# A change to a kernel

A Trainium2 kernel in raw Bass. Each change is traced through the code before it is run; then its result is given, and at the end why.

## The inputs

From the reference program:

~~~python
kernel_name = 'mk_seq_postln_d1_jaxref_r8_6d6125'
~~~

The reference program's inputs, by name, type and shape:

~~~text
L0_attn_x: float32 [16, 512, 128]
L0_attn_w_qkv: float32 [384, 128]
L0_attn_w_proj: float32 [128, 128]
L0_attn_q_norm_w: float32 [8]
L0_attn_k_norm_w: float32 [8]
L0_ffn_w_q: float32 [2048, 128]
L0_ffn_keys: float32 [8, 32, 2, 128]
L0_ffn_expert_down: float32 [1024, 128]
L0_ffn_expert_up: float32 [1024, 128]
L0_ffn_norm_w: float32 [128]
~~~

## The kernel

This version passes the check below. Parts that the changes do not touch are left out, as marked.

~~~python
import concourse.bass as bass
from concourse import mybir
from contextlib import ExitStack
class Signal:
    def __init__(self, sem, per_batch, seed=0):
        self.sem, self.per_batch, self.seed = sem, per_batch, seed
    def value(self, b, n):
        assert self.seed + n >= 1 or (isinstance(b, int) and b * self.per_batch + self.seed + n >= 1)
        return b * self.per_batch + (self.seed + n)
def attention_then_peer_layer(nc, x, w_qkv, w_proj, q_norm_w, k_norm_w, w_q, keys, expert_down, expert_up,
                              norm_w, rope_table, out):
    fp32, bf16, fp16, u16, i32 = (
        mybir.dt.float32, mybir.dt.bfloat16, mybir.dt.float16, mybir.dt.uint16, mybir.dt.int32)
    ALU, ACT, AX = mybir.AluOpType, mybir.ActivationFunctionType, mybir.AxisListType
    P = 128
    BATCH, T, D = x.shape
    NT = T // P
    NH, HD = 16, 8
    NPAIR = NH // 2
# ... lines 20 to 22 left out
    NEXP = expert_down.shape[0]
    NHI = NEXP // P
# ... lines 25 to 30 left out
    UNITS = 5 * 2
    NG = NH // 4
    ctx = ExitStack()
    with ctx:
# ... lines 35 to 40 left out
        ident = sb("ident", [P, P], fp32)
        ident_b = sb("ident_b", [P, P], bf16)
        causal = sb("causal", [P, P], bf16)
        cand_no = sb("cand_no", [P, NCAND, TOPK], u16)
        wqkvT = sb("wqkvT", [P, 3 * D], fp32)
# ... lines 46 to 53 left out
        xa = sb("xa", [P, NT, D], fp32)
        xr = sb("xr", [P, NT, D], fp32)
        xT = sb("xT", [P, T], fp32)
# ... lines 57 to 63 left out
        stack = sb("stack", [P, 2, 2, NH, SLOTS, HD], bf16)
        qT = sb("qT", [P, NPAIR, T], bf16)
        kT = [sb("kT_even", [P, NPAIR, T], bf16), sb("kT_odd", [P, NPAIR, T], bf16)]
# ... lines 67 to 77 stand in the diff
        var = [sb("var1", [P, 2, NT], fp32), sb("var2", [P, 1, NT], fp32)]
        rs = [sb("rs1", [P, 2, NT], fp32), sb("rs2", [P, 1, NT], fp32)]
# ... lines 80 to 85 stand in the diff
        i12 = sb("i12", [P, 2, H, TOPK], fp16)
        candv = sb("candv", [P, 2, H, NCAND], fp32)
# ... lines 88 to 115 left out
        shift = qk_u[:, :, :, :, :].rearrange("p s t h d -> p (s t h d)").bitcast(bf16)\
            .rearrange("p (h c d) -> p h c d", h=NH, c=SLOTS)
        S = [pb("S0"), pb("S1")]
        OV = pb("OV")
# ... lines 120 to 126 stand in the diff
        ROOT_STEPS = 11
        def signal(name, per_batch, seed=0):
            return Signal(sem(name), per_batch, seed)
# ... lines 130 to 136 stand in the diff
        ms_done = signal("ms_done", 2)
        qroot = signal("qroot", 2 * (1 + ROOT_STEPS))
        qn_done = signal("qn_done", 2)
        rope_done = signal("rope_done", 8)
        rot_done = signal("rot_done", 4, 1)
# ... lines 142 to 144 left out
        stack_done = signal("stack_done", 2, 1)
        qT_done = signal("qT_done", NT)
        kT_done = signal("kT_done", NT)
        s_ready = signal("s_ready", NG * UNITS)
        exp_done = signal("exp_done", NG * UNITS, 2)
        pv_done = signal("pv_done", NG, 1)
        oT_done = signal("oT_done", NG, 1)
        rden_done = signal("rden_done", NG)
        o_done = signal("o_done", NG)
        oTn_done = signal("oTn_done", 1)
        ln1 = signal("ln1", 5 + ROOT_STEPS, 5 + ROOT_STEPS)
# ... lines 156 to 162 stand in the diff
        cand_done = signal("cand_done", NT, 1)
        fsel_done = signal("fsel_done", NT)
        top2_done = signal("top2_done", NT)
# ... lines 166 to 172 stand in the diff
        g_free = signal("g_free", 8, 2)
        r2_done = signal("r2_done", 1)
# ... lines 175 to 197 stand in the diff
        def number(uses, use):
            return [name for name, _ in uses].index(use)
        def wait_read(eng, b, uses, i):
            for s, n in uses[i][1]:
                eng.wait_ge(s.sem, s.value(b, n - s.per_batch if i < 0 else n))
        def a_filled(b, use):
# ... lines 204 to 209 stand in the diff
            return f_ready.value(b, number(F_USES, use) + 1)
        def wait_f_empty(eng, b, use):
            wait_read(eng, b, F_USES, number(F_USES, use) - 2)
# ... lines 213 to 216 left out
        def _(sp):
# ... lines 218 to 229 left out
            for dst, src in loads:
                sp.dma_start(dst, src).then_inc(w_loaded, 16)
            def load_xa(b):
                sp.dma_start(xa[:, :, :], x[b].rearrange("(t p) d -> p t d", p=P)).then_inc(xa_loaded.sem, 16)
            def load_xr(b):
                sp.dma_start(xr[:, :, :], x[b].rearrange("(t p) d -> p t d", p=P)).then_inc(xr_loaded.sem, 16)
            def store(b):
# ... lines 237 to 243 stand in the diff
                load_xr(b + 1)
            load_xa(0)
# ... lines 246 to 248 left out
            with sp.Fori(1, BATCH - 1) as b:
# ... lines 250 to 254 left out
            sp.wait_ge(out_stored.sem, out_stored.value(BATCH - 1, 16))
        @block.gpsimd
        def _(pool):
            pool.memset(ident[:, :], 0.0).then_inc(zero_done, 1)
            pool.memset(ident_b[:, :], 0.0).then_inc(zero_done, 1)
# ... lines 260 to 268 left out
            def rotate(b, half):
                pool.wait_ge(qn_done.sem, qn_done.value(b, half + 1))
                pool.wait_ge(stack_done.sem, stack_done.value(b, half))
                for i in range(2):
                    for dst, tab in ((qk_a, cosw), (qk_u, sinw)):
                        w = tab[:, 2 * half + i].unsqueeze(2).to_broadcast([P, 2, NH, HD])
                        pool.tensor_tensor(dst[:, :, i], qk_n[:, :, i], w, ALU.mult).then_inc(rope_done.sem, 1)
                pool.wait_ge(rope_done.sem, rope_done.value(b, 4 * half + 4))
                a, u, r = (x[:, :, :, :, :].rearrange("p s t h d -> p (s t h) d") for x in (qk_a, qk_u, qk_r))
                pool.tensor_tensor(r[:, :, 0:4], a[:, :, 0:4], u[:, :, 4:8], ALU.subtract).then_inc(rot_done.sem, 1)
                pool.tensor_tensor(r[:, :, 4:8], a[:, :, 4:8], u[:, :, 0:4], ALU.add).then_inc(rot_done.sem, 1)
            def split(b, half):
                st = stack[:, :, :, :, :, :].rearrange("p s t h c d -> p (s t h) c d")
                u, r = (x[:, :, :, :, :].rearrange("p s t h d -> p (s t h) d") for x in (qk_u, qk_r))
                pool.wait_ge(first_done.sem, first_done.value(b, half + 1))
                pool.tensor_tensor(u, r, st[:, :, 2, :], ALU.subtract).then_inc(rest_done.sem, 1)
                pool.wait_ge(second_done.sem, second_done.value(b, half + 1))
                pool.tensor_tensor(st[:, 0:32, 4, :], u[:, 0:32], st[:, 0:32, 5, :], ALU.subtract)
                pool.tensor_tensor(st[:, 32:64, 0, :], u[:, 32:64], st[:, 32:64, 5, :], ALU.subtract)\
                    .then_inc(stack_done.sem, 1)
            def candidates(b, t):
                pool.wait_ge(top1_done.sem, top1_done.value(b, t + 1))
                pool.wait_ge(cand_done.sem, cand_done.value(b, t))
# ... lines 292 to 307 left out
                last.then_inc(cand_done.sem, 1)
            def gather(b, t):
                pool.wait_ge(hotc_done.sem, hotc_done.value(b, t + 1))
                g = gat[:, t % 2]
                pool.tensor_tensor(g, g, cande[:, t % 2].unsqueeze(3).to_broadcast([P, H, NCAND, TOPK]), ALU.mult)\
                    .then_inc(gat_done.sem, 1)
# ... lines 314 to 341 stand in the diff
            def normed(b):
                act.wait_ge(f_ready.sem, f_filled(b, "xn"))
                bank = bank_f("xn")
                act.activation(xn[:, :], bank[:, :], ACT.Copy, scale=normw[:, 0:1]).then_inc(xn_done.sem, 1)
            def similarities(b, t):
                act.wait_ge(f_ready.sem, f_filled(b, f"sims{t}"))
                act.wait_ge(top1_done.sem, top1_done.value(b, t - 1))
                bank = bank_f(f"sims{t}")
                act.activation(sims[:, t % 2].rearrange("p s h k -> p (s h k)"), bank[:, :], ACT.Copy)\
                    .then_inc(sims_done.sem, 1)
            def hidden(b, c):
                act.wait_ge(f_ready.sem, f_filled(b, f"hid{c}"))
# ... lines 354 to 365 stand in the diff
                r = qk_r[:, :, :, :, :].rearrange("p s t h d -> p (s t h) d").unsqueeze(2)\
                    .to_broadcast([P, 64, 3, HD])
                act.wait_ge(rot_done.sem, rot_done.value(b, 2 * half + 2))
                act.activation(st[:, 0:32, 0:3, :], r[:, 0:32], ACT.Copy)
                act.activation(st[:, 32:64, 2:5, :], r[:, 32:64], ACT.Copy).then_inc(first_done.sem, 1)
            def second_parts(b, half):
                st = stack[:, :, :, :, :, :].rearrange("p s t h c d -> p (s t h) c d")
                u = qk_u[:, :, :, :, :].rearrange("p s t h d -> p (s t h) d").unsqueeze(2)\
                    .to_broadcast([P, 64, 2, HD])
                act.wait_ge(rest_done.sem, rest_done.value(b, half + 1))
# ... lines 376 to 386 stand in the diff
                    n = g * UNITS + u
                    act.wait_ge(s_ready.sem, s_ready.value(b, n + 1))
                    h = 2 * (u // 5)
                    src = S[n % 2][:, :]
                    if u % 5 == 2:
                        dst = prob[:, h:h + 2, KC_AT[2]:KC_AT[2] + 256]
                        src = src.rearrange("p (h n) -> p h n", h=2)
# ... lines 394 to 396 left out
                    act.activation(dst, src, ACT.Exp, scale=SCALE).then_inc(exp_done.sem, 1)
            def attended(b, g):
# ... lines 399 to 432 stand in the diff
                    transposed(nxt, 3)
# ... lines 434 to 443 stand in the diff
            pe.wait_ge(const_done, 4)
            raw = ([wqkv_raw[:, g, :] for g in range(3)] + [wproj_raw] + [down_raw[:, g, :] for g in range(8)]
                   + [keys_raw[:, c, s, :] for s in range(2) for c in range(2)])
            for bank, quad in zip((S[0], S[1], OV, A), range(4)):
                for i in range(4):
                    last = nc.tensor.transpose(bank[:, i * P:(i + 1) * P], raw[4 * quad + i], ident[:, :])
# ... lines 450 to 457 left out
            pe.wait_ge(set_w, 1)
            pe.wait_ge(bound_steps, 5)
# ... lines 460 to 485 stand in the diff
                        n = t * NH + h
                        if n:
                            pe.wait_ge(peak_done.sem, peak_done.value(b, n))
                        nc.tensor.matmul(A[:, 0:keys_up_to], qT[:, h // 2, t * P:keys_up_to],
                                         kT[h % 2][:, h // 2, 0:keys_up_to], start=True, stop=False,
                                         skip_group_check=True)
                        nc.tensor.matmul(A[:, t * P:keys_up_to], causal[:, :], ident_b[:, :], start=False,
                                         stop=True, skip_group_check=True).then_inc(peak_ready.sem, 1)
                pe.wait_ge(peak_done.sem, peak_done.value(b, NT * NH))
                for t in range(NT):
                    pe.wait_ge(shift_steps.sem, shift_steps.value(b, 1 + 4 * (t + 1)))
                    if t:
# ... lines 498 to 504 stand in the diff
                if g == 0:
                    pe.wait_ge(kT_done.sem, kT_done.value(b, NT))
                for u in units:
                    n = g * UNITS + u
                    pe.wait_ge(exp_done.sem, exp_done.value(b, n - 1))
                    j = 2 * g + u // 5
                    bank = S[n % 2]
# ... lines 512 to 518 left out
            def attend(b, g):
                pe.wait_ge(exp_done.sem, exp_done.value(b, (g + 1) * UNITS))
                pe.wait_ge(oT_done.sem, oT_done.value(b, g))
                if g == 0:
                    pe.wait_ge(ln2.sem, ln2.value(b, 1 - 2 * ln2.per_batch))
                for kc in range(NT):
                    for i in range(4):
                        last = nc.tensor.matmul(
                            OV[32 * i:32 * i + HD + 1, kc * P:T], vp[:, kc, 4 * g + i, :],
                            prob[:, i, KC_AT[kc]:KC_AT[kc] + T - kc * P], start=(kc == 0), stop=(kc == NT - 1),
                            skip_group_check=True)
                last.then_inc(pv_done.sem, 1)
            def transpose_o(b, g):
                pe.wait_ge(oT_done.sem, oT_done.value(b, g + 1))
                wait_a_empty(pe, b, f"o{g}")
# ... lines 534 to 546 stand in the diff
                    last = nc.tensor.matmul(A[:, t * P:(t + 1) * P], oTn[:, t * P:(t + 1) * P], wprojT[:, :],
                                            start=True, stop=True)
                last.then_inc(a_ready.sem, 1)
# ... lines 550 to 555 stand in the diff
            def transpose_yi(b):
                bank = bank_f("xn")
                pe.wait_ge(yi_done.sem, yi_done.value(b, 1))
                wait_f_empty(pe, b, "xn")
# ... lines 560 to 566 stand in the diff
                    wait_f_empty(pe, b, f"hid{c}")
                    nc.tensor.matmul(bank[:, :], downT[:, c * P:(c + 1) * P], xn[:, :], start=True, stop=True)\
                        .then_inc(f_ready.sem, 1)
            def transpose_selection(b):
                bank = bank_f("sel")
                pe.wait_ge(esel_done.sem, esel_done.value(b, NT))
                wait_f_empty(pe, b, "sel")
                for pair in range(2):
                    two = slice(2 * pair, 2 * pair + 2)
                    nc.tensor.transpose(bank[:, pair * P:(pair + 1) * P],
                                        esel[:, two, :].rearrange("p t k -> p (t k)"), ident[:, :])
                    last = nc.tensor.transpose(bank[:, (2 + pair) * P:(3 + pair) * P],
                                               fsel[:, two].rearrange("p t h k -> p (t h k)"), ident[:, :])
                last.then_inc(f_ready.sem, 1)
            def weights(b, chunk):
                if chunk % 4 == 0:
                    pe.wait_ge(hot_done.sem, hot_done.value(b, 2 + chunk // 4))
                pe.wait_ge(g_free.sem, g_free.value(b, chunk - 1))
                pair, bank = chunk // 4, G[chunk % 2]
# ... lines 586 to 592 left out
            def expert_outputs(b):
                pe.wait_ge(g_free.sem, g_free.value(b, 8))
                pe.wait_ge(oT_done.sem, oT_done.value(b, NG if isinstance(b, int) and b == BATCH - 1 else 2 * NG))
                for t in range(NT):
                    for c in range(NHI):
                        last = nc.tensor.matmul(OV[:, t * P:(t + 1) * P], hid[:, c, t * P:(t + 1) * P],
                                                up[:, c, :], start=(c == 0), stop=(c == NHI - 1))
                last.then_inc(ffn_ready.sem, 1)
# ... lines 601 to 649 stand in the diff
                iteration(b, b - 1, b + 1)
            iteration(BATCH - 1, BATCH - 2, None)
            iteration(None, BATCH - 1, None)
        @block.vector
        def _(dve):
            for s in seeded:
# ... lines 656 to 687 left out
            dve.tensor_copy(wprojT[:, :], S[0][:, 3 * P:4 * P]).then_inc(set_ev, 1)
            dve.tensor_copy(downT[:, 0:512], S[1][:, :]).then_inc(set_ev, 1)
            dve.tensor_copy(downT[:, 512:1024], OV[:, :]).then_inc(set_ev, 1)
            dve.tensor_copy(keysT, A[:, :]).then_inc(set_ev, 1)
            dve.wait_ge(set_mm, 1)
            dve.tensor_copy(simW[:, :, :, :].rearrange("p s h k -> p (s h k)"), G[0][:, :]).then_inc(set_w, 1)
            def inverse_root(x, y, t, steps, b, n):
# ... lines 695 to 698 left out
                dve.tensor_scalar(yb, yb, -1.0, float(0x5F3759DF), ALU.mult, ALU.add).then_inc(steps.sem, 1)
                for k in range(n + 2, n + ROOT_STEPS, 3):
# ... lines 701 to 705 left out
                    dve.scalar_tensor_tensor(y, t, 1.5, y, ALU.add, ALU.mult).then_inc(steps.sem, 1)
            def normalise(b, half):
                n = half * (1 + ROOT_STEPS)
                groups = lambda a: a[:, :, :, :, :].rearrange("p s t h d -> p (s t h) d")
                dve.wait_ge(sq_done.sem, sq_done.value(b, 2 * half + 2))
                dve.tensor_reduce(qk_ms[:, :], groups(qk_a), AX.X, ALU.add).then_inc(ms_done.sem, 1)
                dve.wait_ge(ms_done.sem, ms_done.value(b, half + 1))
                dve.tensor_scalar(qk_ms[:, :], qk_ms[:, :], HD * RMS_EPS, None, ALU.add).then_inc(qroot.sem, 1)
                inverse_root(qk_ms[:, :], qk_rs[:, :], qk_t[:, :], qroot, b, n + 1)
                dve.wait_ge(qroot.sem, qroot.value(b, n + 1 + ROOT_STEPS))
                dve.tensor_tensor(groups(qk_n), groups(qk_n), qk_rs[:, :].unsqueeze(2).to_broadcast([P, 64, HD]),
                                  ALU.mult).then_inc(qn_done.sem, 1)
            def shift_by_maxima(b):
# ... lines 719 to 723 left out
                dve.wait_ge(peak_done.sem, peak_done.value(b, NT * NH))
                dve.wait_ge(stack_done.sem, stack_done.value(b, 2))
                dve.memset(shift, 0.0).then_inc(shift_steps.sem, 1)
                for t in range(NT):
# ... lines 728 to 738 left out
                    dve.tensor_tensor(third, peak_rest[:, t, :], second, ALU.subtract)\
# ... lines 740 to 746 stand in the diff
                dve.wait_ge(a_ready.sem, a_filled(b, f"o{g}"))
                heads = A[:, :].rearrange("p (t h c) -> p t h c", t=NT, h=4)
                dve.reciprocal(rden[:, :, :], heads[:, :, :, HD]).then_inc(rden_done.sem, 1)
                dve.wait_ge(rden_done.sem, rden_done.value(b, g + 1))
                dve.tensor_tensor(o[:, :, 4 * g:4 * g + 4, :], heads[:, :, :, 0:HD],
                                  rden[:, :, :].unsqueeze(3).to_broadcast([P, NT, 4, HD]), ALU.mult)\
                    .then_inc(o_done.sem, 1)
# ... lines 754 to 764 left out
            def norm1(b):
                dve.wait_ge(a_ready.sem, a_filled(b, "proj"))
                dve.wait_ge(xr_loaded.sem, xr_loaded.value(b, 16))
                dve.tensor_tensor(r1[:, :, :].rearrange("p t d -> p (t d)"), A[:, :],
                                  xr[:, :, :].rearrange("p t d -> p (t d)"), ALU.add).then_inc(ln1.sem, 1)
                moments(r1, 0, ln1, b)
                dve.tensor_scalar(var[0][:, 0, :], mv[0][:, :, 1], LN_EPS, None, ALU.add)
                dve.tensor_scalar(var[0][:, 1, :], mv[0][:, :, 1], 1.0 + RMS_EPS, RMS_EPS * LN_EPS,
                                  ALU.mult, ALU.add).then_inc(ln1.sem, 1)
                inverse_root(var[0][:, :, :], rs[0][:, :, :], rs_t[:, :, :], ln1, b, 4)
                dve.wait_ge(ln1.sem, ln1.value(b, 4 + ROOT_STEPS))
# ... lines 776 to 779 left out
            def norm1_rows(b):
# ... lines 781 to 783 left out
                last.then_inc(ln1.sem, 1)
            def norm2(b):
                dve.wait_ge(ffn_ready.sem, ffn_ready.value(b, 1))
                dve.wait_ge(out_stored.sem, out_stored.value(b, 0))
# ... lines 788 to 798 left out
            def top_keys(b, t):
# ... lines 800 to 811 left out
            def top_pairs(b, t):
# ... lines 813 to 827 left out
            def selected(b, t):
                dve.wait_ge(gat_done.sem, gat_done.value(b, 2 * t + 2))
                dve.tensor_reduce(esel[:, t, :].rearrange("p (h k) -> p h k", h=H),
                                  gat[:, t % 2, :, 0:10, :].rearrange("p h c k -> p h k c"), AX.X, ALU.add).then_inc(esel_done.sem, 1)
            def decode(b):
                bank = bank_f("sel")
# ... lines 834 to 838 left out
                dve.tensor_scalar(w0, w, 0.0, None, ALU.max).then_inc(dec.sem, 1)
                dve.wait_ge(dec.sem, dec.value(b, 1))
                dve.tensor_scalar(flat(elo[:, :, :]), flat(eint[:, :, :]), P - 1, None, ALU.bitwise_and)
                dve.tensor_scalar(flat(ehi[:, :, :]), flat(eint[:, :, :]), NEXP - P, None, ALU.bitwise_and)
                dve.scalar_tensor_tensor(flat(wrest[:, :, :]), w, 0.0, w0, ALU.max, ALU.subtract)\
                    .then_inc(dec.sem, 1)
                dve.wait_ge(dec.sem, dec.value(b, 2))
                dve.tensor_copy(w1, flat(wrest[:, :, :])).then_inc(dec.sem, 1)
                dve.wait_ge(dec.sem, dec.value(b, 3))
                dve.tensor_tensor(w2, flat(wrest[:, :, :]), w1, ALU.subtract).then_inc(dec.sem, 1)
            def one_hots(b, los):
                dve.wait_ge(dec.sem, dec.value(b, 4))
                for lo in los:
                    last = dve.tensor_scalar(onehot[:, lo, :, :], elo[:, :, :], float(lo), None, ALU.is_equal)
# ... lines 853 to 857 left out
            def weighted_one_hots(b, pair):
                dve.wait_ge(hot_done.sem, hot_done.value(b, 1))
                if pair == 1:
                    dve.wait_ge(g_ready.sem, g_ready.value(b, 4))
                for part in range(3):
                    for i in range(2):
                        rows = slice(64 * i, 64 * i + 64)
                        w = wpart[rows, part, pair, :].unsqueeze(1).to_broadcast([64, NHI, P])
                        last = dve.tensor_tensor(whot[rows, part, i], hot_hi[rows, :, pair * P:pair * P + P], w,
                                                 ALU.mult)
                last.then_inc(hot_done.sem, 1)
            def apply_weights(b, chunk):
                if chunk == 0:
                    dve.wait_ge(hid_done.sem, hid_done.value(b, NHI))
                dve.wait_ge(g_ready.sem, g_ready.value(b, chunk + 1))
                pair, t0 = chunk // 4, chunk % 4 * 32
                h = hid[:, :, :].rearrange("p c (a s t) -> p a s c t", a=2, s=2)[:, pair, :, :, t0:t0 + 32]
# ... lines 875 to 942 stand in the diff
                iteration(b, b - 1, b + 1)
            iteration(BATCH - 1, BATCH - 2, None)
            iteration(None, BATCH - 1, None)
# ... lines 946 to 965 left out
~~~

## The check

Each version is built for the chip and then run in the instruction-level simulator with its race detector on. The run must end, and the outputs must be finite and agree with the reference within bounds. A version can fail by a data race, a semaphore race, a deadlock, NaN or inf, wrong values, a read of memory that it has not written, or a refusal by the build. The simulator fills memory that was never written with NaN and refuses most reads of bytes that still belong to an earlier tile.

## Change 1, to the kernel above

~~~diff
--- before.py
+++ after.py
@@ -67,11 +67,9 @@
         vp = sb("vp", [P, NT, NH, HD + 1], fp32)
         prob = sb("prob", [P, 4, PCOLS], fp32)
         xn = sb("xn", [P, T], fp32)
-        oT = xn
         rden = sb("rden", [P, NT, 4], fp32)
         r2 = sb("r2", [P, NT, D], fp32)
         o = r2[:, :, :].rearrange("p t (h d) -> p t h d", h=NH)
-        oTn = xT
         r1 = xr
         stats = sb("stats", [P, NT, 6], fp32)
         mv = [sb("mv1", [P, NT, 2], fp32), sb("mv2", [P, NT, 2], fp32)]
@@ -80,6 +78,7 @@
         rs_t = sb("rs_t", [P, 2, NT], fp32)
         y = sb("y", [P, NT, D], fp32)
         yi = sb("yi", [P, NT, D], fp32)
+        oT = oTn = yi[:, :, :].rearrange("p t d -> p (t d)")
         sims = sb("sims", [P, 2, 2, H, NK], fp32)
         topv = sb("topv", [P, NT, 2, H, TOPK], fp32)
         topi = sb("topi", [P, NT, 2, H, TOPK], u16)
@@ -120,7 +119,8 @@
         A = pb("A")
         F = [pb("F0"), pb("F1")]
         G = [pb("G0"), pb("G1")]
-        A_b = A[:, :].bitcast(bf16).rearrange("p (j t) -> p j t", j=NPAIR)
+        def stacked(bank):
+            return bank[:, :].bitcast(bf16).rearrange("p (j t) -> p j t", j=NPAIR)
         w_loaded, const_done, zero_done = sem("w_loaded"), sem("const_done"), sem("zero_done")
         set_tr, set_ev, set_mm, set_w = sem("set_tr"), sem("set_ev"), sem("set_mm"), sem("set_w")
         waits_passed = sem("waits_passed")
@@ -130,7 +130,8 @@
         xa_loaded = signal("xa_loaded", 16)
         xr_loaded = signal("xr_loaded", 16)
         out_stored = signal("out_stored", 16, 32)
-        a_ready = signal("a_ready", 19)
+        a_ready = signal("a_ready", 6)
+        c_ready = signal("c_ready", 13)
         xT_done = signal("xT_done", 1)
         sq_done = signal("sq_done", NT)
         v_done = signal("v_done", NT)
@@ -156,7 +157,7 @@
         yi_done = signal("yi_done", 1)
         f_ready = signal("f_ready", 14)
         xn_done = signal("xn_done", 1)
-        sims_done = signal("sims_done", NT)
+        sims_done = signal("sims_done", NT, 1)
         topv_done = signal("topv_done", NT)
         top1_done = signal("top1_done", NT, 2)
         i12_done = signal("i12_done", NT)
@@ -166,7 +167,7 @@
         hotc_done = signal("hotc_done", NT)
         gat_done = signal("gat_done", 2 * NT)
         esel_done = signal("esel_done", NT)
-        hid_done = signal("hid_done", NHI, 1)
+        hid_done = signal("hid_done", NHI)
         dec = signal("dec", 4, 4)
         hot_done = signal("hot_done", 3)
         g_ready = signal("g_ready", 8)
@@ -175,23 +176,23 @@
         ffn_ready = signal("ffn_ready", 1)
         ln2 = signal("ln2", 4 + ROOT_STEPS, 2 * (4 + ROOT_STEPS))
         out_ready = signal("out_ready", 1)
-        seeded = [out_stored, hid_done, rot_done, stack_done, exp_done, pv_done, oT_done, ln1, dec, ln2, cand_done, top1_done, g_free]
+        seeded = [out_stored, sims_done, rot_done, stack_done, exp_done, pv_done, oT_done, ln1, dec, ln2, cand_done, top1_done, g_free]
         peak_ready = signal("peak_ready", NT * NH)
         peak_done = signal("peak_done", NT * NH)
         shift_steps = signal("shift_steps", 1 + 4 * NT)
         shift_turned = signal("shift_turned", NT)
         shift_added = signal("shift_added", NT)
         bound_steps = sem("bound_steps")
-        A_USES = [("xT", [(xT_done, 1)])]
-        for half in range(2):
-            A_USES += [(f"qkv{t}", [(v_done, t + 1)]) for t in (2 * half, 2 * half + 1)]
+        A_USES = [(f"o{g}", [(o_done, g + 1)]) for g in range(NG)]
+        A_USES += [("oTn", [(oTn_done, 1)]), ("proj", [(ln1, 1)])]
+        C_USES = [("xT", [(xT_done, 1)])]
+        C_USES += [(f"qkv{t}", [(v_done, t + 1)]) for t in range(NT)]
         for t in range(NT):
-            A_USES += [(f"Q{t}", [(qT_done, t + 1)]), (f"K{t}", [(kT_done, t + 1)])]
-        A_USES += [(f"o{g}", [(o_done, g + 1)]) for g in range(NG)]
-        A_USES += [("oTn", [(oTn_done, 1)]), ("proj", [(ln1, 1)])]
+            C_USES += [(f"Q{t}", [(qT_done, t + 1)]), (f"K{t}", [(kT_done, t + 1)])]
         F_USES = [("xn", [(xn_done, 1)])]
-        F_USES += [(f"sims{t}", [(sims_done, t + 1)]) for t in range(NT)]
+        F_USES += [(f"sims{t}", [(sims_done, t + 1)]) for t in (0, 1)]
         F_USES += [(f"hid{c}", [(hid_done, c + 1)]) for c in range(NHI)]
+        F_USES += [(f"sims{t}", [(sims_done, t + 1)]) for t in (2, 3)]
         F_USES += [("sel", [(dec, 2)])]
         def pass_wait(eng):
             eng.sem_inc(waits_passed, 1)
@@ -204,6 +205,16 @@
             return a_ready.value(b, number(A_USES, use) + 1)
         def wait_a_empty(eng, b, use):
             wait_read(eng, b, A_USES, number(A_USES, use) - 1)
+        def bank_c(use):
+            return S[number(C_USES, use) % 2]
+        def c_filled(b, use):
+            return c_ready.value(b, number(C_USES, use) + 1)
+        def wait_c_empty(eng, b, use):
+            i = number(C_USES, use) - 2
+            if i < 0:
+                eng.wait_ge(exp_done.sem, exp_done.value(b, 0))
+            else:
+                wait_read(eng, b, C_USES, i)
         def bank_f(use):
             return F[number(F_USES, use) % 2]
         def f_filled(b, use):
@@ -237,7 +248,7 @@
                 sp.wait_ge(out_ready.sem, out_ready.value(b, 1))
                 sp.dma_start(out[b].rearrange("(t p) d -> p t d", p=P), r2[:, :, :]).then_inc(out_stored.sem, 16)
             def next_xa(b):
-                sp.wait_ge(a_ready.sem, a_filled(b, "xT"))
+                sp.wait_ge(c_ready.sem, c_filled(b, "xT"))
                 load_xa(b + 1)
             def next_xr(b):
                 sp.wait_ge(ln1.sem, ln1.value(b, ln1.per_batch))
@@ -314,28 +325,26 @@
                 pool.wait_ge(gat_done.sem, gat_done.value(b, 2 * t + 1))
                 pool.tensor_tensor(g[:, :, 0:10], g[:, :, 0:10], g[:, :, 10:20], ALU.add)\
                     .then_inc(gat_done.sem, 1)
-            def iteration(b, nxt):
-                if b is not None:
-                    candidates(b, 0)
-                if nxt is not None:
-                    rotate(nxt, 0)
-                    split(nxt, 0)
-                if b is not None:
-                    candidates(b, 1)
-                    gather(b, 0)
-                    candidates(b, 2)
-                if nxt is not None:
-                    rotate(nxt, 1)
-                    split(nxt, 1)
-                if b is not None:
-                    gather(b, 1)
-                    candidates(b, 3)
-                    gather(b, 2)
-                    gather(b, 3)
-            iteration(None, 0)
-            with pool.Fori(0, BATCH - 1) as b:
-                iteration(b, b + 1)
-            iteration(BATCH - 1, None)
+            def iteration(b, late, nxt):
+                if late is not None:
+                    candidates(late, 0)
+                    candidates(late, 1)
+                    gather(late, 0)
+                    candidates(late, 2)
+                    gather(late, 1)
+                    candidates(late, 3)
+                    gather(late, 2)
+                    gather(late, 3)
+                if nxt is not None:
+                    for half in range(2):
+                        rotate(nxt, half)
+                        split(nxt, half)
+            iteration(None, None, 0)
+            iteration(0, None, 1)
+            with pool.Fori(1, BATCH - 1) as b:
+                iteration(b, b - 1, b + 1)
+            iteration(BATCH - 1, BATCH - 2, None)
+            iteration(None, BATCH - 1, None)
         @block.scalar
         def _(act):
             act.wait_ge(w_loaded, 160)
@@ -354,12 +363,13 @@
                 bank = bank_f(f"hid{c}")
                 act.activation(hid[:, c, :], bank[:, :], ACT.Gelu).then_inc(hid_done.sem, 1)
             def taken_qkv(b, t):
-                act.wait_ge(a_ready.sem, a_filled(b, f"qkv{t}"))
+                act.wait_ge(c_ready.sem, c_filled(b, f"qkv{t}"))
+                bank = bank_c(f"qkv{t}")
                 act.wait_ge(rot_done.sem, rot_done.value(b, t // 2 * 2))
-                sides = A[:, 0:2 * D].rearrange("p (s h d) -> p s h d", s=2, h=NH)
+                sides = bank[:, 0:2 * D].rearrange("p (s h d) -> p s h d", s=2, h=NH)
                 act.activation(qk_a[:, :, t % 2], sides, ACT.Square)
                 act.activation(qk_n[:, :, t % 2], sides, ACT.Copy).then_inc(sq_done.sem, 1)
-                act.activation(vp[:, t, :, 0:HD], A[:, 2 * D:3 * D].rearrange("p (h d) -> p h d", h=NH), ACT.Copy)\
+                act.activation(vp[:, t, :, 0:HD], bank[:, 2 * D:3 * D].rearrange("p (h d) -> p h d", h=NH), ACT.Copy)\
                     .then_inc(v_done.sem, 1)
             def first_parts(b, half):
                 st = stack[:, :, :, :, :, :].rearrange("p s t h c d -> p (s t h) c d")
@@ -376,11 +386,13 @@
                 act.activation(st[:, 0:32, 3:6:2, :], u[:, 0:32], ACT.Copy)
                 act.activation(st[:, 32:64, 1:6:4, :], u[:, 32:64], ACT.Copy).then_inc(second_done.sem, 1)
             def transposed(b, t):
-                act.wait_ge(a_ready.sem, a_filled(b, f"Q{t}"))
-                act.activation(qT[:, :, t * P:(t + 1) * P], A_b, ACT.Copy).then_inc(qT_done.sem, 1)
-                act.wait_ge(a_ready.sem, a_filled(b, f"K{t}"))
-                act.activation(kT[0][0:64, :, t * P:(t + 1) * P], A_b[0:64], ACT.Copy)
-                act.activation(kT[1][64:128, :, t * P:(t + 1) * P], A_b[64:128], ACT.Copy).then_inc(kT_done.sem, 1)
+                act.wait_ge(c_ready.sem, c_filled(b, f"Q{t}"))
+                act.activation(qT[:, :, t * P:(t + 1) * P], stacked(bank_c(f"Q{t}")), ACT.Copy)\
+                    .then_inc(qT_done.sem, 1)
+                act.wait_ge(c_ready.sem, c_filled(b, f"K{t}"))
+                src = stacked(bank_c(f"K{t}"))
+                act.activation(kT[0][0:64, :, t * P:(t + 1) * P], src[0:64], ACT.Copy)
+                act.activation(kT[1][64:128, :, t * P:(t + 1) * P], src[64:128], ACT.Copy).then_inc(kT_done.sem, 1)
             def exps(b, g):
                 act.wait_ge(pv_done.sem, pv_done.value(b, g))
                 for u in range(UNITS):
@@ -399,34 +411,36 @@
                 act.wait_ge(pv_done.sem, pv_done.value(b, g + 1))
                 if g:
                     act.wait_ge(a_ready.sem, a_filled(b, f"o{g - 1}"))
-                act.activation(oT[:, :], OV[:, :], ACT.Copy).then_inc(oT_done.sem, 1)
-            def iteration(b, nxt):
-                if b is not None:
-                    for g in range(NG):
+                act.activation(oT, OV[:, :], ACT.Copy).then_inc(oT_done.sem, 1)
+            def iteration(b, late, nxt):
+                for g in range(NG):
+                    if b is not None:
                         exps(b, g)
                         attended(b, g)
-                    act.wait_ge(a_ready.sem, a_filled(b, "oTn"))
-                    act.activation(oTn[:, :], A[:, :], ACT.Copy).then_inc(oTn_done.sem, 1)
-                    normed(b)
-                    similarities(b, 0)
-                    similarities(b, 1)
-                if nxt is not None:
-                    act.wait_ge(a_ready.sem, a_filled(nxt, "xT"))
-                    act.activation(xT[:, :], A[:, :], ACT.Copy).then_inc(xT_done.sem, 1)
+                    if late is not None and g < 2:
+                        similarities(late, 2 + g)
+                if nxt is not None:
+                    act.wait_ge(c_ready.sem, c_filled(nxt, "xT"))
+                    act.activation(xT[:, :], bank_c("xT")[:, :], ACT.Copy).then_inc(xT_done.sem, 1)
                     taken_qkv(nxt, 0)
                     taken_qkv(nxt, 1)
                 if b is not None:
-                    similarities(b, 2)
+                    act.wait_ge(a_ready.sem, a_filled(b, "oTn"))
+                    act.activation(oTn, A[:, :], ACT.Copy).then_inc(oTn_done.sem, 1)
                 if nxt is not None:
                     first_parts(nxt, 0)
                     taken_qkv(nxt, 2)
                     taken_qkv(nxt, 3)
                     second_parts(nxt, 0)
                 if b is not None:
-                    similarities(b, 3)
+                    normed(b)
                 if nxt is not None:
                     transposed(nxt, 0)
                     transposed(nxt, 1)
+                if b is not None:
+                    similarities(b, 0)
+                    similarities(b, 1)
+                if nxt is not None:
                     first_parts(nxt, 1)
                     second_parts(nxt, 1)
                     transposed(nxt, 2)
@@ -434,10 +448,12 @@
                 if b is not None:
                     for c in range(NHI):
                         hidden(b, c)
-            iteration(None, 0)
-            with act.Fori(0, BATCH - 1) as b:
-                iteration(b, b + 1)
-            iteration(BATCH - 1, None)
+            iteration(None, None, 0)
+            iteration(0, None, 1)
+            with act.Fori(1, BATCH - 1) as b:
+                iteration(b, b - 1, b + 1)
+            iteration(BATCH - 1, BATCH - 2, None)
+            iteration(None, BATCH - 1, None)
         @block.tensor
         def _(pe):
             pe.wait_ge(w_loaded, 160)
@@ -460,26 +476,27 @@
             far_scores = pe.value_load(far[0:1, 0:1], min_val=0, max_val=1)
             def transpose_x(b):
                 pe.wait_ge(xa_loaded.sem, xa_loaded.value(b, 16))
-                wait_a_empty(pe, b, "xT")
-                for t in range(NT):
-                    last = nc.tensor.transpose(A[:, t * P:(t + 1) * P], xa[:, t, :], ident[:, :])
-                last.then_inc(a_ready.sem, 1)
+                wait_c_empty(pe, b, "xT")
+                for t in range(NT):
+                    last = nc.tensor.transpose(bank_c("xT")[:, t * P:(t + 1) * P], xa[:, t, :], ident[:, :])
+                last.then_inc(c_ready.sem, 1)
             def project_qkv(b, t):
                 if t == 0:
                     pe.wait_ge(xT_done.sem, xT_done.value(b, 1))
-                wait_a_empty(pe, b, f"qkv{t}")
-                nc.tensor.matmul(A[:, 0:3 * D], xT[:, t * P:(t + 1) * P], wqkvT[:, :], start=True, stop=True)\
-                    .then_inc(a_ready.sem, 1)
+                wait_c_empty(pe, b, f"qkv{t}")
+                nc.tensor.matmul(bank_c(f"qkv{t}")[:, 0:3 * D], xT[:, t * P:(t + 1) * P], wqkvT[:, :], start=True, stop=True)\
+                    .then_inc(c_ready.sem, 1)
             def transpose_stack(b, t):
                 pe.wait_ge(stack_done.sem, stack_done.value(b, t // 2 + 1))
                 for side, use in enumerate("QK"):
-                    wait_a_empty(pe, b, f"{use}{t}")
+                    wait_c_empty(pe, b, f"{use}{t}")
                     st = stack[:, side, t % 2].rearrange("p (j h) s d -> p j (h s d)", h=2)
                     for j in range(NPAIR):
-                        last = nc.tensor.transpose(A_b[:, j, :], st[:, j, :], ident_b[:, :])
-                    last.then_inc(a_ready.sem, 1)
+                        last = nc.tensor.transpose(stacked(bank_c(f"{use}{t}"))[:, j, :], st[:, j, :], ident_b[:, :])
+                    last.then_inc(c_ready.sem, 1)
             def shift_by_maxima(b):
                 pe.wait_ge(kT_done.sem, kT_done.value(b, NT))
+                wait_a_empty(pe, b, "o0")
                 for t in range(NT):
                     keys_up_to = (t + 1) * P
                     for h in range(NH):
@@ -498,7 +515,7 @@
                         pe.wait_ge(shift_added.sem, shift_added.value(b, t))
                     st = shift.rearrange("p (j h) c d -> p j (h c d)", h=2)
                     for j in range(NPAIR):
-                        last = nc.tensor.transpose(A_b[:, j, :], st[:, j, :], ident_b[:, :])
+                        last = nc.tensor.transpose(stacked(A)[:, j, :], st[:, j, :], ident_b[:, :])
                     last.then_inc(shift_turned.sem, 1)
                 pe.wait_ge(shift_added.sem, shift_added.value(b, NT))
             def scores(b, g, units):
@@ -534,13 +551,14 @@
                 for t in range(NT):
                     last = nc.tensor.transpose(A[:, t * P:(t + 1) * P], oT[:, t * P:(t + 1) * P], ident[:, :])
                 last.then_inc(a_ready.sem, 1)
-            def project_out(b):
+            def turn_outputs(b):
                 pe.wait_ge(o_done.sem, o_done.value(b, NG))
                 wait_a_empty(pe, b, "oTn")
                 for t in range(NT):
                     last = nc.tensor.transpose(A[:, t * P:(t + 1) * P],
                                                o[:, t].rearrange("p h d -> p (h d)"), ident[:, :])
                 last.then_inc(a_ready.sem, 1)
+            def project_out(b):
                 pe.wait_ge(oTn_done.sem, oTn_done.value(b, 1))
                 wait_a_empty(pe, b, "proj")
                 for t in range(NT):
@@ -550,6 +568,7 @@
             def project_similarities(b, t):
                 bank = bank_f(f"sims{t}")
                 wait_f_empty(pe, b, f"sims{t}")
+                pe.wait_ge(xn_done.sem, xn_done.value(b, 1))
                 nc.tensor.matmul(bank[:, :], xn[:, t * P:(t + 1) * P],
                                  simW[:, :, :, :].rearrange("p s h k -> p (s h k)"), start=True, stop=True)\
                     .then_inc(f_ready.sem, 1)
@@ -560,7 +579,6 @@
                 for t in range(NT):
                     last = nc.tensor.transpose(bank[:, t * P:(t + 1) * P], yi[:, t, :], ident[:, :])
                 last.then_inc(f_ready.sem, 1)
-                pe.wait_ge(xn_done.sem, xn_done.value(b, 1))
             def hidden_products(b):
                 for c in range(NHI):
                     bank = bank_f(f"hid{c}")
@@ -601,49 +619,59 @@
             def iteration(b, late, nxt):
                 if b is not None:
                     scores(b, 0, range(UNITS))
-                    for g in range(1, NG):
+                    if late is not None:
+                        project_similarities(late, 2)
+                    scores(b, 1, range(0, 2))
+                    attend(b, 0)
+                    scores(b, 1, range(2, UNITS))
+                    transpose_o(b, 0)
+                    if late is not None:
+                        project_similarities(late, 3)
+                    for g in range(2, NG):
                         scores(b, g, range(0, 2))
                         attend(b, g - 1)
                         scores(b, g, range(2, UNITS))
                         transpose_o(b, g - 1)
                     attend(b, NG - 1)
+                else:
+                    for t in (2, 3) if late is not None else ():
+                        project_similarities(late, t)
+                if nxt is not None:
+                    transpose_x(nxt)
+                if b is not None:
                     transpose_o(b, NG - 1)
-                    project_out(b)
-                if nxt is not None:
-                    transpose_x(nxt)
-                if b is not None:
-                    transpose_yi(b)
-                    for t in range(NT):
-                        project_similarities(b, t)
-                if late is not None:
-                    weights(late, 0)
                 if nxt is not None:
                     project_qkv(nxt, 0)
                     project_qkv(nxt, 1)
+                if b is not None:
+                    turn_outputs(b)
+                    project_out(b)
                 if late is not None:
-                    weights(late, 1)
-                    weights(late, 2)
+                    transpose_selection(late)
                 if nxt is not None:
                     project_qkv(nxt, 2)
                     project_qkv(nxt, 3)
-                if late is not None:
-                    weights(late, 3)
-                if nxt is not None:
                     transpose_stack(nxt, 0)
                     transpose_stack(nxt, 1)
-                if late is not None:
-                    for chunk in range(4, 8):
-                        weights(late, chunk)
+                if b is not None:
+                    transpose_yi(b)
                 if nxt is not None:
                     transpose_stack(nxt, 2)
                     transpose_stack(nxt, 3)
                     with pe.If(far_scores != 0):
                         shift_by_maxima(nxt)
                 if late is not None:
+                    for chunk in range(0, 4):
+                        weights(late, chunk)
+                if b is not None:
+                    project_similarities(b, 0)
+                    project_similarities(b, 1)
+                if late is not None:
+                    for chunk in range(4, 8):
+                        weights(late, chunk)
                     expert_outputs(late)
                 if b is not None:
                     hidden_products(b)
-                    transpose_selection(b)
             iteration(None, None, 0)
             iteration(0, None, 1)
             with pe.Fori(1, BATCH - 1) as b:
@@ -740,7 +768,7 @@
                         .then_inc(shift_steps.sem, 1)
                     dve.wait_ge(shift_turned.sem, shift_turned.value(b, t + 1))
                     qt = qT[:, :, t * P:(t + 1) * P]
-                    dve.tensor_tensor(qt, qt, A_b, ALU.add).then_inc(shift_added.sem, 1)
+                    dve.tensor_tensor(qt, qt, stacked(A), ALU.add).then_inc(shift_added.sem, 1)
             def normalise_o(b, g):
                 if g == 0:
                     dve.wait_ge(out_stored.sem, out_stored.value(b, -16))
@@ -875,68 +903,53 @@
                 g = G[chunk % 2][:, :].rearrange("p (t s c) -> p s c t", s=2, c=NHI)
                 dve.tensor_tensor(h, g, h, ALU.mult).then_inc(g_free.sem, 1)
             def iteration(b, late, nxt):
+                if late is not None:
+                    top_keys(late, 0)
+                    top_keys(late, 1)
+                    top_pairs(late, 0)
+                    top_keys(late, 2)
+                    top_pairs(late, 1)
+                    selected(late, 0)
                 if b is not None:
                     normalise_o(b, 0)
                 if late is not None:
-                    one_hots(late, range(0, 40))
+                    top_keys(late, 3)
+                    top_pairs(late, 2)
+                    selected(late, 1)
                 if b is not None:
                     normalise_o(b, 1)
                 if late is not None:
-                    one_hots(late, range(40, 80))
+                    top_pairs(late, 3)
+                    selected(late, 2)
+                    selected(late, 3)
                 if b is not None:
                     normalise_o(b, 2)
+                    normalise_o(b, 3)
+                if nxt is not None:
+                    normalise(nxt, 0)
+                if b is not None:
+                    norm1(b)
                 if late is not None:
-                    one_hots(late, range(80, P))
+                    decode(late)
+                    one_hots(late, range(0, 32))
+                if nxt is not None:
+                    normalise(nxt, 1)
+                if late is not None:
+                    one_hots(late, range(32, P))
                     hi_one_hots(late)
                     weighted_one_hots(late, 0)
-                if b is not None:
-                    normalise_o(b, 3)
-                    norm1(b)
-                    top_keys(b, 0)
-                if late is not None:
-                    apply_weights(late, 0)
-                if nxt is not None:
-                    normalise(nxt, 0)
-                if b is not None:
-                    top_keys(b, 1)
-                if late is not None:
-                    apply_weights(late, 1)
-                    apply_weights(late, 2)
-                if b is not None:
-                    top_keys(b, 2)
-                if late is not None:
-                    apply_weights(late, 3)
-                    weighted_one_hots(late, 1)
-                if b is not None:
-                    top_pairs(b, 0)
-                    top_keys(b, 3)
-                if nxt is not None:
-                    normalise(nxt, 1)
-                if late is not None:
-                    apply_weights(late, 4)
-                if b is not None:
-                    top_pairs(b, 1)
-                    selected(b, 0)
-                if late is not None:
-                    apply_weights(late, 5)
-                    apply_weights(late, 6)
-                if b is not None:
-                    top_pairs(b, 2)
-                    selected(b, 1)
-                if late is not None:
-                    apply_weights(late, 7)
                 if nxt is not None:
                     with dve.If(far_scores != 0):
                         shift_by_maxima(nxt)
-                if b is not None:
-                    top_pairs(b, 3)
-                    selected(b, 2)
-                    selected(b, 3)
                 if late is not None:
+                    for chunk in range(0, 4):
+                        apply_weights(late, chunk)
+                    weighted_one_hots(late, 1)
+                    for chunk in range(4, 8):
+                        apply_weights(late, chunk)
                     norm2(late)
                 if b is not None:
                     norm1_rows(b)
-                    decode(b)
             iteration(None, None, 0)
             iteration(0, None, 1)
             with dve.Fori(1, BATCH - 1) as b:
~~~

### Trace

1. Hunks in order.
 - Buffers: `oT` leaves `xn`, `oTn` leaves `xT`; both become a flat view of `yi`.
 - `stacked(bank)` replaces `A_b`.
 - Signals: `a_ready` 19→6, new `c_ready` 13; `sims_done` seeded 1, `hid_done` unseeded.
 - `A_USES` keeps o0..o3, oTn, proj. `C_USES` takes xT, qkv0..3, Q/K0..3 on S0/S1. `F_USES` moves sims2 and sims3 behind hid.
 - New `bank_c`, `c_filled`, `wait_c_empty`.
 - SP: `next_xa` waits on `c_ready`.
 - Pool: all late candidates and gathers first, then rotate/split for nxt.
 - ACT: new banks, and a new order with similarities 2, 3 one iteration late.
 - PE: new banks, `turn_outputs` split off `project_out`, `xn_done` wait moved into `project_similarities`, new order.
 - DVE: `stacked(A)`, new order, top keys/pairs/selected/decode now for late.

2. Counts. `A_USES` has 4+1+1 = 6 and `C_USES` 1+4+8 = 13. With NHI = 8 (`downT` 1024 columns), `F_USES` has 1+2+8+2+1 = 14. All match their `per_batch`. C numbering: xT 0 (S0), qkv0 1 (S1), qkv1 2 (S0), qkv2 3, qkv3 4, Q0 5 (S1), K0 6 (S0), Q1 7 (S1), K1 8 (S0), up to K3 12 (S0).

3. Can the seeds make a wait pass early? `sims_done.value(b, n)` is 4b+1+n. `wait_f_empty` for xn uses index -2, which is sims3, n = 4-4 = 0, giving 4b+1: all earlier sims have been read. For sims0, index -1 is sel, `dec` = 4b+4-2 = 4b+2, the second decode step of b-1. `hid_done` is now waited on only with n ≥ 1 in the printed lines. These values are right.

4. Does `yi` survive its three roles? ACT writes `oT`; PE reads it in `transpose_o`. ACT writes `oTn` after `a_filled(b, "oTn")` = 6b+5, which follows o3's increment. The Trainium skill (TensorE: Matmul & The Clock Gate) states that matmuls start and end in program order, so o3's transposes are finished. The write of `yi` in `norm1` (lines left out) sits behind `a_filled(b, "proj")` at its head. The next `oT` write follows `normed(b)`, which waits for `transpose_yi(b)`. Whether `norm1_rows` reads `yi` is in left-out lines; the verdict does not use it.

5. S banks shared by scores and C uses. `transpose_x(nxt)` and qkv0 wait `exp_done.value(nxt, 0)` = 40·nxt+2, meaning all 40 exps of b are done. In the other direction `scores(b, 0)` waits `kT_done.value(b, NT)`; ACT's queue is strict FIFO and K3 is its last C read. A has `wait_a_empty(pe, b, "o0")` before the far-score branch: `ln1` = 16b+1. No open bank conflict shows.

6. Prologue, `iteration(None, None, 0)`. PE issues xT, qkv0..3, then `transpose_stack(0, 0)` and `(0, 1)`. ACT, with b None, skips `normed` and goes from `second_parts(0, 0)` straight to `transposed(0, 0)`. PE's Q1 waits index 7-2 = 5, Q0: `qT_done.value(0, 1)` = 1, which ACT supplies. The prologue drains; `qT_done` ends at 4, `kT_done` at 4, and `f_ready` is still 0.

7. `iteration(0, None, 1)`, first part. PE runs scores and attends 0..3, `transpose_x(1)`, `transpose_o(0, 3)`, qkv0, qkv1 of batch 1. ACT runs exps/attended, xT, `taken_qkv(1, 0)`, `(1, 1)`, then oTn. PE's `turn_outputs(0)` needs `o_done` 4 from DVE, whose `normalise_o(0, 3)` precedes `normalise(1, 0)`. `project_out(0)` needs `oTn_done`, which ACT gives after qkv1 has been taken. This far each wait has a producer ahead of it.

8. Next on ACT: `first_parts(1, 0)` needs `rot_done`, hence Pool `rotate(1, 0)` and DVE `normalise(1, 0)`, both reachable. Then `taken_qkv(1, 2)`, `(1, 3)`, `second_parts(1, 0)`. PE's qkv2 and qkv3 wait `v_done` of t = 0 and 1, already met. Pool `split(1, 0)` gives `stack_done`, so PE enters `transpose_stack(1, 0)`: Q0 waits qkv2's `v_done`, K0 waits qkv3's `v_done`. Both pass and `c_ready` rises.

9. Does the order of `normed` on ACT against `transpose_yi` on PE hold? The ACT lines are:
 `second_parts(nxt, 0)` / `normed(b)` / `transposed(nxt, 0)` / `transposed(nxt, 1)`.
 The PE lines are:
 `transpose_stack(nxt, 0)` / `transpose_stack(nxt, 1)` / `transpose_yi(b)`.
 ACT in `normed(0)` waits `f_ready` ≥ `f_filled(0, "xn")` = 0+0+1 = 1. The only increment that can raise `f_ready` from 0 here is the one ending `transpose_yi(0)`; no earlier PE instruction in this trip touches `f_ready`, because late is None.

10. PE in `transpose_stack(1, 1)`, use Q1: `wait_c_empty` takes i = 7-2 = 5, `("Q0", [(qT_done, 1)])`, so it waits `qT_done.value(1, 1)` = 1·4+1 = 5. The semaphore stands at 4. The fifth increment is ACT's first activation in `transposed(1, 0)`, which lies behind `normed(0)`. `transpose_yi(0)` lies behind this PE wait. Each side waits for the other.

11. Can a seed or another engine break the loop? `qT_done` and `f_ready` are not in `seeded`, and the printed lines show no other incrementer. The two C banks leave no slack for a third transpose: Q0 is in S1, K0 in S0, and Q1 needs S1. PE's reordering only pulls weight loads ahead, so `transpose_yi` cannot pass a sequencer wait. DVE's `norm1(0)` sets `yi_done`, which does not help. The loop is closed on every schedule.

12. Remaining places, briefly. DVE/Pool order for late: tk0, tk1, tp0, tk2, tp1, sel0 against c0, c1, g0, c2, g1 has no cycle in the printed waits. `weighted_one_hots(late, 1)` waits `g_ready` 4, and PE issues `weights` 0..3 before it needs `hot_done` 3. `expert_outputs(late)` waits `oT_done` for attended(b, 3), which has been issued. None of these is reached before the stop in steps 9 and 10.

13. Weighing: buffers, seeds and bank handovers trace cleanly in the printed lines, while the two-engine cycle is certain in the first trip that has both b and nxt. The forecast is a deadlock: ACT held in `normed(0)` on `f_ready` ≥ 1, PE held before Q1 of batch 1 on `qT_done` ≥ 5.

Verdict before the run: it deadlocks (chance of passing: 3 in 100).

### Result

The version deadlocked.

~~~text
DeadlockException: Deadlock detected!
simulate(): machine quiescent with 47 timeline(s) still parked — deadlock:
  core 0 I-175: parked on SemWait { wait: SyncWait { sync_type: semaphore, id: 121, ant_name: Some("first_done"), wait_mode: sem_ge_imm, wait_value: Some(4), wait_reg: None }, receive_overhead_ns: 35 }
  core 0 I-1900: parked on SemWait { wait: SyncWait { sync_type: semaphore, id: 125, ant_name: Some("qT_done"), wait_mode: sem_ge_imm, wait_value: Some(5), wait_reg: None }, receive_overhead_ns: 29 }
[cut]
~~~

## Trying a fix

Steps 9 to 11 already found the stop. The message's `qT_done` at `wait_value: Some(5)` is PE's Q1 wait; `first_done` at 4 is Pool in `split(1, 1)`, held downstream of ACT in `normed(0)`. The rest is cut. `similarities(b, 0)` before `first_parts(nxt, 1)` closes the same loop through `transpose_stack(nxt, 2)`, so it moves too.

~~~diff
--- before.py
+++ after.py
@@ -433,12 +433,9 @@
                     taken_qkv(nxt, 3)
                     second_parts(nxt, 0)
-                if b is not None:
-                    normed(b)
                 if nxt is not None:
                     transposed(nxt, 0)
                     transposed(nxt, 1)
                 if b is not None:
-                    similarities(b, 0)
-                    similarities(b, 1)
+                    normed(b)
                 if nxt is not None:
                     first_parts(nxt, 1)
@@ -447,4 +444,6 @@
                     transposed(nxt, 3)
                 if b is not None:
+                    similarities(b, 0)
+                    similarities(b, 1)
                     for c in range(NHI):
                         hidden(b, c)
~~~

ACT now consumes PE's products in PE's order: Q/K 0 and 1, xn, Q/K 2 and 3, sims0, sims1, hid. `first_parts(nxt, 1)` still follows `transposed(nxt, 1)`, so `stack` is not overwritten early. No count or buffer changes, and DVE needs these sims only in the next trip. The remaining risk is a race or a value fault from the change's other moves, in left-out lines, that the deadlock hid. A pass is likely. Chance of passing: 84 in 100.

The patched version passed the check.

The run confirms that the move on ACT lets the check end clean; the patched version was not run on a chip. It cures the fault by reordering work, with no wait added. `similarities(b, 0)` and `(b, 1)` give up their place ahead of `first_parts(nxt, 1)`. Moving them was not tested alone. The try's reading of `first_done` rests on its left-out declaration, so it is only likely.

## Why change 1 failed

The rule comes from the code: a stream issues its waits in order, so two or more streams stand still when each waits for an increment that lies behind the wait of the next, round a closed loop, and nothing else supplies those increments. A chip would hang too (not run); the Trainium skill's hang-debugging page lists unsatisfiable semaphore waits as a usual cause. Before the change, PE issued `transpose_yi(b)` and all the similarity products ahead of any `transpose_stack(nxt, ...)`.

The trace in hindsight. Steps 9 and 10 decided it, and both hold. The recount gives the same 6, 13 and 14 uses, the same use numbers and the same seed values. The trace missed the second crossing, between `similarities(b, 0)` on ACT and `transpose_stack(nxt, 2)` on PE; step 12 checked only the late work. That loop runs through Pool: PE waits for `stack_done` from `split(nxt, 1)`, which waits for `first_done` from ACT's `first_parts(nxt, 1)`. Step 5 misplaces one wait: `wait_a_empty(pe, b, "o0")` stands in `shift_by_maxima`, so it is inside the far-score branch, not before it. The deadlock does not turn on this. Step 4 left open whether `norm1_rows` reads `yi`, because those lines are left out. The patched version keeps the same aliasing and passes, so the simulator accepts it.

To carry over. When work on in-order engines is re-interleaved, list their issue orders side by side and check every wait that crosses them, through a third engine too, in each kind of trip. After finding one cycle, check the remaining crossings as well, since here moving `normed(b)` alone would, by the printed lines, leave another.
